# A change to a kernel

A Trainium2 kernel in raw Bass. Each change is traced through the code before it is run; then its result is given, and at the end why.

## The inputs

From the reference program:

~~~python
kernel_name = 'mk_macaron_d1_jaxref_r8_a8f6b9'
_drawn_inputs = setup_inputs
def setup_inputs(seed: int=0):
    np.random.seed(seed)
    _w = jnp.asarray
    def _L0_attn_setup():
        import jax, jax.numpy as jnp
        import numpy as np
        B, L = (2, 512)
        D_MODEL, D_INNER, D_STATE, D_CONV, DT_RANK = (128, 256, 16, 4, 64)
        EPS = 1e-05
        key = jax.random.key(seed)
        ks = jax.random.split(key, 8)
        s = lambda k, shape, scale=0.02: jax.random.normal(k, shape, jnp.float32) * scale
        A_init = jnp.tile(jnp.arange(1, D_STATE + 1, dtype=jnp.float32), (D_INNER, 1))
        return {'x': jax.random.normal(ks[0], (B, L, D_MODEL), jnp.float32), 'W_in': s(ks[1], (D_MODEL, 2 * D_INNER)), 'conv_w': s(ks[2], (D_INNER, D_CONV), 0.2), 'conv_b': jnp.zeros((D_INNER,), jnp.float32), 'W_x': s(ks[3], (D_INNER, DT_RANK + 2 * D_STATE)), 'W_dt': s(ks[4], (DT_RANK, D_INNER), 0.1), 'b_dt': jnp.full((D_INNER,), -4.6, jnp.float32), 'A_log': jnp.log(A_init), 'D_skip': jnp.ones((D_INNER,), jnp.float32), 'W_out': s(ks[5], (D_INNER, D_MODEL)), 'ln_g': jnp.ones((D_MODEL,), jnp.float32), 'ln_b': jnp.zeros((D_MODEL,), jnp.float32)}
    _L0_attn_in = _L0_attn_setup()
    def _L0_ffn_setup():
        import jax, jax.numpy as jnp
        import numpy as np
        B, S, DIM, FFN, E = (4, 256, 128, 512, 8)
        key = jax.random.key(seed)
        k0, k1, k2, k3 = jax.random.split(key, 4)
        scale = 0.02
        return {'hidden_states': jax.random.normal(k0, (B, S, DIM), jnp.float32), 'router_w': jax.random.normal(k1, (DIM, E), jnp.float32) * scale, 'router_b': jnp.zeros((E,), jnp.float32), 'w1': jax.random.normal(k2, (E, DIM, 2 * FFN), jnp.float32) * scale, 'w2': jax.random.normal(k3, (E, FFN, DIM), jnp.float32) * scale}
    _L0_ffn_in = _L0_ffn_setup()
    _d = {'L0_attn_x': _L0_attn_in['x'], 'L0_attn_W_in': _L0_attn_in['W_in'], 'L0_attn_conv_w': _L0_attn_in['conv_w'], 'L0_attn_conv_b': _L0_attn_in['conv_b'], 'L0_attn_W_x': _L0_attn_in['W_x'], 'L0_attn_W_dt': _L0_attn_in['W_dt'], 'L0_attn_b_dt': _L0_attn_in['b_dt'], 'L0_attn_A_log': _L0_attn_in['A_log'], 'L0_attn_D_skip': _L0_attn_in['D_skip'], 'L0_attn_W_out': _L0_attn_in['W_out'], 'L0_attn_ln_g': _L0_attn_in['ln_g'], 'L0_attn_ln_b': _L0_attn_in['ln_b'], 'L0_ffn_router_w': _L0_ffn_in['router_w'], 'L0_ffn_router_b': _L0_ffn_in['router_b'], 'L0_ffn_w1': _L0_ffn_in['w1'], 'L0_ffn_w2': _L0_ffn_in['w2']}
    _x0 = _d['L0_attn_x']
    _d['L0_attn_x'] = jax.random.normal(jax.random.fold_in(jax.random.key(seed), 1), (2, 1024, 128), dtype=_x0.dtype)
    del _x0
    return _d
def setup_inputs(seed=0):
    import zlib
    import numpy as np
    out = dict(_drawn_inputs(seed))
    spreads = {'L0_attn_conv_b': (0.0, 0.1),
     'L0_attn_b_dt': (-4.599999904632568, 0.6),
     'L0_attn_D_skip': (1.0, 0.2),
     'L0_attn_ln_g': (1.0, 0.2),
     'L0_attn_ln_b': (0.0, 0.1),
     'L0_ffn_router_b': (0.0, 0.8)}
    factors = {'L0_attn_W_x': 8.0,
     'L0_attn_W_dt': 8.0,
     'L0_attn_A_log': 8.0,
     'L0_ffn_router_w': 8.0,
     'L0_ffn_w1': 8.0,
     'L0_ffn_w2': 8.0}
    for name, (base, spread) in spreads.items():
        noise = np.random.default_rng([zlib.crc32(name.encode()), seed]).standard_normal(out[name].shape)
        drawn = base * np.exp(spread * noise) if base else spread * noise
        out[name] = jnp.asarray(drawn.astype(out[name].dtype))
    for name, factor in factors.items():
        out[name] = (out[name] * factor).astype(out[name].dtype)
    return out
~~~

## The kernel

This version passes the check below. Parts that the changes do not touch are left out, as marked.

~~~python
from contextlib import ExitStack
import concourse.bass as bass
from concourse import mybir
ALU = mybir.AluOpType
ACT = mybir.ActivationFunctionType
AX = mybir.AxisListType
F32 = mybir.dt.float32
BF16 = mybir.dt.bfloat16
I32 = mybir.dt.int32
U32 = mybir.dt.uint32
P = 128
EPS = 1e-5
GROUP = 4
def macaron_kernel(nc, x_in, W_in, conv_w, conv_b, W_x, W_dt, b_dt, A_log, D_skip, W_out, ln_g, ln_b,
                   router_w, router_b, w1, w2, out):
    B, L, D = x_in.shape
    N = B * L
    NT = N // P
    NG = NT // GROUP
    E = router_w.shape[1]
    F = w2.shape[1]
    FC = F // P
    DI = W_out.shape[0]
    NH = DI // P
    S = A_log.shape[1]
    TAPS = conv_w.shape[1]
    R = W_dt.shape[0]
    BC = R + 2 * S
    CH = 512
    NC = N // CH
    CPB = L // CH
    SLOT_TILES = (N + E * (P - 1)) // P
    PAD = TAPS - 1
    LOG_P = P.bit_length() - 1
    M_LOADS = 9 + 2 * NH
    RW = D + 4
    PROB, RSTD, SHIFT = D, D + 1, D + 2
    XS_RING, AHEAD, YS_RING = 10, 8, 4
# ... lines 39 to 44 stand in the diff
    assert D == P and NH == 2 and E == 8 and 2 * S == 32 and SLOT_TILES % 2 == 1
    with ExitStack() as ctx:
        def sb(name, shape, dt=F32):
            return ctx.enter_context(nc.sbuf_tensor(name, shape, dt))
        def sem(name):
            return ctx.enter_context(nc.semaphore(name))
        token_rows = nc.dram_tensor("token_rows", (N, RW), F32).ap()
        c_rows = nc.dram_tensor("c_rows", (S, N), F32).ap()
        x_rows = nc.dram_tensor("x_rows", (N, D), F32).ap()
        B_diag = nc.dram_tensor("B_diag", (B, S, 2, P * P), F32).ap()
        ident = sb("ident", [P, P])
        centre = sb("centre", [P, P])
        earlier = sb("earlier", [P, P], BF16)
        ones = sb("ones", [P, P], BF16)
        before_less = sb("before_less", [P, P], BF16)
        expert_iota_i = sb("expert_iota_i", [P, NT, E], I32)
        expert_eighth = sb("expert_eighth", [P, NT, E])
        tile_base_i = sb("tile_base_i", [P, SLOT_TILES], I32)
        tile_base = sb("tile_base", [P, SLOT_TILES])
        token_tile_i = sb("token_tile_i", [P, NT], I32)
        token_tile = sb("token_tile", [P, NT], BF16)
        lane_number = sb("lane_number", [P, P, 2], BF16)
        tile_number = sb("tile_number", [P, SLOT_TILES, 2], BF16)
        partition_i = sb("partition_i", [P, 1], I32)
        partition = sb("partition", [P, 1])
        scan_keep = sb("scan_keep", [P, E, NT])
        minus_big = sb("minus_big", [P, E])
        w1_sb = sb("w1_sb", [P, E * 2 * F])
        w2_sb = sb("w2_sb", [P, E * FC * D])
        router_sb = sb("router_sb", [P, E])
        router_c = sb("router_c", [P, E])
        router_b_sb = sb("router_b_sb", [P, E])
        W_in_sb = sb("W_in_sb", [P, 2 * DI])
        W_x_sb = sb("W_x_sb", [P, NH, BC])
        W_dt_sb = sb("W_dt_sb", [BC + 1, DI])
        W_out_sb = sb("W_out_sb", [P, NH, D])
        conv_w_sb = sb("conv_w_sb", [P, NH, TAPS])
        conv_b_sb = sb("conv_b_sb", [P, NH])
        D_skip_sb = sb("D_skip_sb", [P, NH])
        D_diag = sb("D_diag", [P, NH, P])
        A_sb = sb("A_sb", [P, NH, S])
        neg_A = sb("neg_A", [P, NH * S])
        ln_g_sb = sb("ln_g_sb", [P, D])
        ln_b_sb = sb("ln_b_sb", [P, D])
        x_tok = sb("x_tok", [P, NT, RW])
        xn_tok = sb("xn_tok", [P, NT * D])
        xnT = sb("xnT", [P, N])
        stats = sb("stats", [P, NT, 6])
        mean_sum = sb("mean_sum", [P, NT])
        mean_diff = sb("mean_diff", [P, NT])
        spread = sb("spread", [P, NT])
        std = sb("std", [P, NT])
        var_sb = sb("var_sb", [P, NT])
        eps_sb = sb("eps_sb", [P, 1])
        rstd_try = sb("rstd_try", [P, NT])
# ... lines 100 to 103 left out
        rstd, shift = x_tok[:, :, RSTD], x_tok[:, :, SHIFT]
# ... lines 105 to 134 left out
        assert (C_RING + HC_RING + CPB) * L == E * 2 * F and CPB == B == NH == 2
        phase = sb("phase", [P, NH * B * (PAD + L) + 16 * CH])
# ... lines 137 to 150 left out
        xs_sb, xsn_sb, xsT_sb, w1_tile, gate_sb, u_sb, ys_sb, lanes, tiles1, tiles2 = carve(
            (P, XS_RING, RW), (P, NORM_RING, D), (P, TURN_RING, P), (P, W1_RING, 2 * F), (P, 2, F), (P, U_RING, F),
            (P, YS_RING, D),
# ... lines 154 to 157 left out
        xc_pre, _, soft_early = carve(
            (P, NH, B, PAD + L), (P, (8 + SCALED_RING) * CPB * CH - NH * B * (PAD + L)), (P, CPB, NH, CH))
# ... lines 160 to 173 left out
        B_cols = sb("B_cols", [P, NT, S])
        psum = ctx.enter_context(nc.psum_tensor("psum", [P, 8, 512], F32))
        loaded_x = [sem(f"loaded_x{g}") for g in range(NG)]
        loaded_small = sem("loaded_small")
        loaded_w = [sem("loaded_w_early"), sem("loaded_w_rest")]
        experts_landed = sem("experts_landed")
# ... lines 180 to 189 left out
        def ffn_sems(tag, n):
# ... lines 191 to 197 left out
            f["xs_loaded"], f["xs_before"] = xs_loaded, xs_before
# ... lines 199 to 201 left out
        xs_loaded = [sem(f"xs_loaded{k}") for k in range(XS_RING)]
        ys_stored = [sem(f"ys_stored{k}") for k in range(YS_RING)]
        x_back = [sem(f"x_back{g}") for g in range(NG)]
        FF = [ffn_sems("ffn0", 0), ffn_sems("ffn1", 1)]
        FF[0].update({n: sem(f"ffn0_{n}") for n in ("router_psum", "router_ready")})
        M = {n: sem(f"m_{n}") for n in (
            "A_exp", "neg_A_ready", "pads_clear", "xc_psum", "z_psum", "xc_pre_ready", "silu_z_ready",
            "conv_step", "xc_ready", "proj_psum", "dtxT_dve", "hC_last", "v_psum", "soft_abs_ready", "soft_exp_ready",
            "soft_ln_ready", "round_ready", "dve_err_ready", "dve_log_ready", "dt_ready",
            "dtx_ready", "lifted", "bc_ready", "x_plus_b", "dtxT_psum", "dtxT_ready", "B_cols_psum", "B_cols_ready",
            "scaled_ready", "dBx_psum", "dA_ready", "scan_done", "hC_ready", "summed", "yz_ready", "yzT_psum", "yzT_ready", "o_psum",
            "w1_again", "W_centred", "o_squared", "o_std_ready", "o_scaled", "x_ready")}
        M["zeros_ready"], M["diag_clear"] = sem("m_zeros_ready"), sem("m_diag_clear")
        M["diag_stored"] = [sem(f"m_diag_stored{b}") for b in range(B)]
        M["diag_loaded"] = [sem(f"m_diag_loaded{r}") for r in range(DIAG_RING)]
        M["c_stored"] = [sem(f"m_c_stored{b}") for b in range(B)]
        M["C_loaded"] = [sem(f"m_C_loaded{r}") for r in range(C_RING)]
        M["norm"] = {**norm_sems("m"), "xnT_psum": sem("m_xnT_psum"), "xnT_ready": sem("m_xnT_ready")}
        def x_row(j):
            return x_tok[:, j, 0:D]
        def norm_variance(dve, s, src, arrives, tiles):
            for j in range(tiles.start, tiles.stop):
                if arrives and j % GROUP == 0:
                    signal, count = arrives[j // GROUP]
# ... lines 226 to 228 left out
        def norm_spread(dve, s, last, tiles):
# ... lines 230 to 234 left out
            chain(dve, nc.vector.scalar_tensor_tensor(out=diff, in0=diff, scalar=D / 4.0, in1=diff, op0=ALU.mult,
# ... lines 236 to 241 left out
        def norm_rstd(dve, s, tiles, turn):
            fix, guess, variance = rstd_fix[:, tiles], rstd_try[:, tiles], var_sb[:, tiles]
            dve.wait_ge(s["var_ready"], turn)
            nc.vector.tensor_scalar(variance, spread[:, tiles], 1.0 / D, EPS, ALU.mult, ALU.add)
# ... lines 246 to 252 left out
        ALL = slice(0, NT)
# ... lines 254 to 256 left out
        def normalise_vector(s, src, j):
            nc.vector.tensor_scalar(xn_tok[:, j * D:(j + 1) * D], src(j), x_tok[:, j, RSTD:RSTD + 1],
                                    x_tok[:, j, SHIFT:SHIFT + 1], ALU.mult, ALU.add).then_inc(s["xn_even"], 1)
        def normalise_scalar(s, src, j):
            nc.scalar.activation(xn_tok[:, j * D:(j + 1) * D], src(j), ACT.Identity, bias=x_tok[:, j, SHIFT:SHIFT + 1],
                                 scale=x_tok[:, j, RSTD:RSTD + 1]).then_inc(s["xn_odd"], 1)
        def deviation(act, s, tiles=ALL, turn=1):
            act.wait_ge(s["var_ready"], turn)
            nc.scalar.activation(std[:, tiles], spread[:, tiles], ACT.Sqrt, bias=eps_sb[:, 0:1], scale=1.0 / D
# ... lines 266 to 277 left out
        by_token = "(j p) d -> p j d"
        def wait_scattered(sp, f):
            for k in range(YS_RING):
                sp.wait_ge(f["ys_stored"][k], f["ys_before"][k] + 16 * ((SLOT_TILES - 1 - k) // YS_RING + 1))
        def store_rows(sp, f):
            sp.wait_ge(f["row_ready"], 1)
            for g in range(0, NG, 2):
                store_group(nc.sync, f, g)
        def store_group(engine, f, g):
            engine.dma_start(token_rows[g * CH:(g + 1) * CH, :].rearrange(by_token, p=P),
                             x_tok[:, g * GROUP:(g + 1) * GROUP, :]).then_inc(f["row_stored"], 16)
        def ys_bank(t):
            return psum[:, 6 - t % 2, 0:D]
        def xsT_bank(t):
            return psum[:, 7 - 3 * (t % 2), 0:P]
        def ffn_gpsimd(pool, f, into):
            def gather(t):
# ... lines 295 to 298 left out
                nc.gpsimd.indirect_dma_start(xs_sb[:, t % XS_RING, :], None, token_rows,
                                             bass.IndirectOffsetOnAxis(ap=token_row[:, t:t + 1], axis=0)
                                             ).then_inc(f["xs_loaded"][t % XS_RING], 16)
# ... lines 302 to 305 left out
            pool.wait_ge(f["row_stored"], 16 * NG)
# ... lines 307 to 313 left out
        def ffn_vector(dve, f, arrives):
# ... lines 315 to 338 left out
            nc.vector.tensor_scalar(x_tok[:, :, PROB], expo_sum[:], 0.5, None, ALU.mult).then_inc(f["row_ready"], 1)
# ... lines 340 to 365 left out
            for g in range(NG):
                pairs = slice(g * GROUP // 2, (g + 1) * GROUP // 2)
                nc.vector.tensor_tensor(at_lane[:, pairs], by_pairs(slot_parts[:, 1, g * GROUP:(g + 1) * GROUP], P),
                                        lane_number[:].unsqueeze(1).broadcast_to([P, GROUP // 2, P, 2]),
                                        ALU.is_equal).then_inc(f["at_lane_ready"], 1)
            first, rest = slice(0, FULL), slice(FULL, SLOT_TILES)
            again = slice(0, SLOT_TILES - FULL)
# ... lines 373 to 395 left out
            def pick(t):
                e = nc.vector.value_load(tile_expert[0:1, t:t + 1], min_val=0, max_val=E - 1)
                if arrives:
                    dve.wait_ge(experts_landed, e + 1)
# ... lines 400 to 410 left out
            def give(t):
                dve.wait_ge(f["ys_psum"], t + 1)
                dve.wait_ge(f["xs_loaded"][t % XS_RING], f["xs_before"][t % XS_RING] + 16 * (t // XS_RING + 1))
                if t >= YS_RING:
                    dve.wait_ge(f["ys_stored"][t % YS_RING], f["ys_before"][t % YS_RING] + 16 * (t // YS_RING))
                nc.vector.scalar_tensor_tensor(out=ys_sb[:, t % YS_RING, :], in0=ys_bank(t),
                                               scalar=xs_sb[:, t % XS_RING, PROB:PROB + 1],
                                               in1=xs_sb[:, t % XS_RING, 0:D], op0=ALU.mult, op1=ALU.add
# ... lines 419 to 434 left out
        def ffn_scalar(act, f, centred):
# ... lines 436 to 439 left out
            for g in range(NG):
                act.wait_ge(f["xT_psum"], g + 1)
                nc.scalar.copy(xnT[:, g * CH:(g + 1) * CH], psum[:, g, :]).then_inc(f["xT_ready"], 1)
# ... lines 443 to 450 left out
            for g in range(1, NG, 2):
                store_group(nc.scalar, f, g)
            def norm(t):
                act.wait_ge(f["xs_loaded"][t % XS_RING], f["xs_before"][t % XS_RING] + 16 * (t // XS_RING + 1))
# ... lines 455 to 457 left out
                nc.scalar.activation(xsn_sb[:, t % NORM_RING, :], xs[:, 0:D], ACT.Identity, bias=xs[:, SHIFT:SHIFT + 1],
# ... lines 459 to 481 left out
        def ffn_tensor(pe, f, arrives):
# ... lines 483 to 487 left out
            def turn_x(g):
                if arrives:
                    pe.wait_ge(arrives[g], 16)
                else:
                    pe.wait_ge(M["x_ready"], GROUP * (g + 1))
                for k in range(GROUP):
                    last = nc.tensor.transpose(psum[:, g, k * P:(k + 1) * P], x_row(g * GROUP + k), ident[:])
                last.then_inc(f["xT_psum"], 1)
            def score(g):
# ... lines 497 to 499 left out
                for j in range(g * GROUP, (g + 1) * GROUP):
# ... lines 501 to 525 left out
            for j in range(NT):
                pe.wait_ge(f["at_lane_ready"], j // GROUP + 1)
# ... lines 528 to 535 left out
            pe.wait_ge(f["token_row_ready"], 1)
            keep_warm(11, 0)
            pe.wait_ge(f["tile_expert_ready"], 1)
            def turn(t):
                pe.wait_ge(f["xsn_ready"], t + 1)
                if t >= 2:
                    pe.wait_ge(f["xsT_ready"], t - 1)
                nc.tensor.transpose(xsT_bank(t), xsn_sb[:, t % NORM_RING, :], ident[:]).then_inc(f["xsT_psum"], 1)
            def hidden(t, part):
                k = t % 2
                if part == 0:
                    pe.wait_ge(f["xsT_ready"], t + 1)
                    pe.wait_ge(f["w1_ready"], t + 1)
                if t >= 2:
                    pe.wait_ge(f["u_ready" if part else "gate_ready"], t - 1)
                for c in range(FC):
                    last = nc.tensor.matmul(psum[:, 2 * k + part, c * P:(c + 1) * P],
                                            w1_tile[:, t % W1_RING, part * F + c * P:part * F + (c + 1) * P],
                                            xsT_sb[:, t % TURN_RING, :], start=True, stop=True)
                last.then_inc(f["h_g" if part else "h_a"], 1)
            def down(t):
                e = nc.tensor.value_load(tile_expert[0:1, t:t + 1], min_val=0, max_val=E - 1)
                pe.wait_ge(f["u_ready"], t + 1)
                if t >= 2:
                    pe.wait_ge(f["ys_ready"], t - 1)
                for c in range(FC):
                    last = nc.tensor.matmul(ys_bank(t), u_sb[:, t % U_RING, c * P:(c + 1) * P],
                                            w2_sb[:, ds(e * (FC * D) + c * D, D)], start=(c == 0), stop=(c == FC - 1))
                last.then_inc(f["ys_psum"], 1)
            turn(0)
            for t in range(SLOT_TILES - 1):
                hidden(t, 0)
                if not t:
                    turn(1)
                hidden(t, 1)
                if t + 2 < SLOT_TILES:
                    turn(t + 2)
                if t >= LAG:
                    down(t - LAG)
            hidden(SLOT_TILES - 1, 0)
            down(SLOT_TILES - 3)
            hidden(SLOT_TILES - 1, 1)
            down(SLOT_TILES - 2)
            down(SLOT_TILES - 1)
        with nc.Block(no_gpsimd_drain=True) as block:
            @block.sync
            def _(sp):
                sp.dma_start(router_sb[:], router_w).then_inc(loaded_small, 16)
                sp.dma_start(router_b_sb[:], router_b.partition_broadcast(P)).then_inc(loaded_small, 16)
                for g in range(NG):
                    sp.dma_start(x_tok[:, g * GROUP:(g + 1) * GROUP, 0:D],
                                 x_in.rearrange("b l d -> (b l) d")[g * CH:(g + 1) * CH, :].rearrange(by_token, p=P)
                                 ).then_inc(loaded_x[g], 16)
                for e in range(E):
                    if e == EARLY_EXPERTS:
# ... lines 591 to 603 stand in the diff
                        (W_x_sb[:], W_x.rearrange("(h p) r -> p h r", p=P)),
                        (conv_w_sb[:], conv_w.rearrange("(h p) k -> p h k", p=P)),
                        (A_sb[:], A_log.rearrange("(h p) s -> p h s", p=P)),
                        *((t[:, h:h + 1], v[h * P:(h + 1) * P].unsqueeze(1)) for h in range(NH)
# ... lines 608 to 619 stand in the diff
                nc.gpsimd.affine_select(out=ident[:], in_=ident[:], compare_op=ALU.not_equal, fill=1.0, base=0,
                                        pattern=[[-1, P]], channel_multiplier=1).then_inc(ident_ready, 1)
                pool.wait_ge(ident_ready, 1)
                nc.gpsimd.tensor_scalar(centre[:], ident[:], -1.0 / D, None, ALU.add).then_inc(centre_ready, 1)
                nc.gpsimd.memset(x_tok[:, :, SHIFT + 1:RW], 0.0)
                nc.gpsimd.memset(eps_sb[:], EPS)
                pool_chain(pool, nc.gpsimd.memset(ones[:], 1.0))
                pool_chain(pool, nc.gpsimd.affine_select(out=earlier[:], in_=ones[:], compare_op=ALU.is_ge,
                                                         fill=0.0, base=-1, pattern=[[1, P]],
                                                         channel_multiplier=-1))
                pool_chain(pool, nc.gpsimd.tensor_tensor(before_less[:], earlier[:], ones[:], ALU.subtract))
                nc.gpsimd.iota(expert_iota_i[:], [[0, NT], [1, E]], base=0, channel_multiplier=0)
                nc.gpsimd.iota(tile_base_i[:], [[P, SLOT_TILES]], base=0, channel_multiplier=0)
                lane_number_i = dt[:, 1, 0:2 * P].bitcast(I32).rearrange("p (m k) -> p m k", k=2)
                tile_number_i = dt[:, 0, 0:2 * SLOT_TILES].bitcast(I32).rearrange("p (t k) -> p t k", k=2)
                nc.gpsimd.iota(lane_number_i, [[1, P], [0, 2]], base=0, channel_multiplier=0)
                nc.gpsimd.iota(tile_number_i, [[1, SLOT_TILES], [0, 2]], base=0, channel_multiplier=0)
                nc.gpsimd.iota(token_tile_i[:], [[P, NT]], base=0, channel_multiplier=0)
                pool_chain(pool, nc.gpsimd.iota(partition_i[:], [[0, 1]], base=0, channel_multiplier=1))
                nc.gpsimd.tensor_copy(lane_number[:], lane_number_i)
                nc.gpsimd.tensor_copy(tile_number[:], tile_number_i)
                nc.gpsimd.tensor_copy(tile_base[:], tile_base_i[:])
                nc.gpsimd.tensor_copy(token_tile[:], token_tile_i[:])
                nc.gpsimd.tensor_copy(partition[:], partition_i[:])
                pool_chain(pool, nc.gpsimd.tensor_copy(expert_eighth[:], expert_iota_i[:]))
                nc.gpsimd.tensor_scalar(expert_eighth[:], expert_eighth[:], 1.0 / E, None, ALU.mult)
                nc.gpsimd.memset(minus_big[:], -BIG)
                pool_chain(pool, nc.gpsimd.memset(scan_keep[:], 1.0))
                nc.gpsimd.memset(scan_keep[:, :, 0:1], 0.0).then_inc(consts_ready, 1)
                nc.gpsimd.memset(dt[:, 0, :], 0.0).then_inc(M["zeros_ready"], 1)
                ffn_gpsimd(pool, FF[0], x_rows)
            @block.vector
            def _(dve):
                landed = [(loaded_x[g], 16) for g in range(NG)]
                norm_statistics(dve, FF[0], x_row, landed)
                ffn_vector(dve, FF[0], landed)
            @block.scalar
            def _(act):
                ffn_scalar(act, FF[0], True)
            @block.tensor
            def _(pe):
                pe.wait_ge(ident_ready, 1)
                keep_warm(8, 4)
                ffn_tensor(pe, FF[0], loaded_x)
        chunk = [slice(c * CH, (c + 1) * CH) for c in range(NC)]
        batch = [slice(b * L, (b + 1) * L) for b in range(B)]
        def two_banks(at):
            return psum[:, at:at + 2, :].rearrange("p k t -> p (k t)")
        SLOTS = 2
        dBx_bank = [two_banks(2 * (1 - slot)) for slot in range(SLOTS)]
        Y_AT = 2 * SLOTS
        y_bank = [two_banks(Y_AT + 2 * q) for q in range(CPB)]
        yzT = xc
        yzT_bank = [dBx_bank[0], dBx_bank[0], y_bank[0], y_bank[1]]
        O_PARTS = [(0, GROUP), (GROUP, GROUP), (2 * GROUP, GROUP), (3 * GROUP, 2), (NT - 2, 2)]
        def o_rows(j, count=1):
            bank = Y_AT + 1 if j >= NT - 2 else j // GROUP
            return psum[:, bank, j % GROUP * D:(j % GROUP + count) * D]
        SKIP_BEHIND = range(8, 8 + 2 * TB, 2)
        LAST = 2
        UNITS = [(b, s, h) for b in range(B) for s in range(S) for h in range(NH)]
        PAIRS = [(b, s) for b in range(B) for s in range(S)]
        K = len(UNITS)
        KB = K // B
        def centre_W_out(dve):
            chain(dve, nc.vector.tensor_reduce(W_mean[:], W_out_sb[:], AX.X, ALU.add))
            chain(dve, nc.vector.tensor_scalar(W_mean[:], W_mean[:], 1.0 / D, None, ALU.mult))
            nc.vector.tensor_tensor(W_out_sb[:], W_out_sb[:], W_mean[:].unsqueeze(2).broadcast_to([P, NH, D]),
                                    ALU.subtract).then_inc(M["W_centred"], 1)
        EARLY_STATES = 3
        def diagonal(b, states, t):
            first = B_diag[b, states.start, t, 0:1]
            return bass.AP(first.tensor, first.offset, [[P + 1, P], [2 * P * P, states.stop - states.start], [1, 1]])
        def recurrence_sync(sp):
            def store_C(b):
                for c in range(b * CPB, (b + 1) * CPB):
                    sp.wait_ge(M["bc_ready"], c + 1)
                    sp.dma_start(c_rows[:, chunk[c]], proj_sb[R + S:BC, c, :]).then_inc(M["c_stored"][b], 16)
            def store_diagonals(b, states):
                sp.wait_ge(M["B_cols_ready"], b + 1)
                for t in range(DIAG_TILES):
                    sp.dma_start(diagonal(b, states, t), B_cols[:, b * TB + ACT_TILES + t, states],
                                 allow_slow_non_contiguous=True).then_inc(M["diag_stored"][b], 16)
            def load_diagonals(j):
                b, s = PAIRS[j]
                stores = 1 if b or s < EARLY_STATES else 2
                sp.wait_ge(M["diag_stored"][b], 16 * DIAG_TILES * stores)
                if j == 2:
                    sp.wait_ge(M["dtxT_psum"], CPB)
                if j >= DIAG_RING:
                    sp.wait_ge(M["dBx_psum"], NH * (j - DIAG_RING + 1))
                sp.dma_start(diag[j % DIAG_RING], B_diag[b, s].rearrange("j (p n) -> p j n", p=P)
                             ).then_inc(M["diag_loaded"][j % DIAG_RING], 16)
            store_C(0)
            sp.wait_ge(M["diag_clear"], 16 * 2 * B)
            store_diagonals(0, slice(0, EARLY_STATES))
            store_C(1)
            for j, (b, s) in enumerate(PAIRS):
                if j == EARLY_STATES:
                    store_diagonals(0, slice(EARLY_STATES, S))
                    store_diagonals(1, slice(0, S))
                load_diagonals(j)
                if s == 0:
                    sp.wait_ge(M["c_stored"][b], 16 * CPB)
                if j >= C_RING:
                    sp.wait_ge(M["hC_ready"], NH * (j - C_RING + 1))
                sp.dma_start(C_sb[:, j % C_RING, :], c_rows[s, batch[b]].partition_broadcast(P)
                             ).then_inc(M["C_loaded"][j % C_RING], 16)
            sp.wait_ge(M["hC_last"], LAST)
            sp.wait_ge(M["summed"], K)
            for e in range(E):
                sp.dma_start(w1_sb[:, e * 2 * F:(e + 1) * 2 * F], w1[e]).then_inc(M["w1_again"], 16)
        def recurrence_gpsimd(pool):
            for k, (b, s, h) in enumerate(UNITS[:K - LAST]):
                j = k // NH
                pool.wait_ge(M["C_loaded"][j % C_RING], 16 * (j // C_RING + 1))
                pool.wait_ge(M["scan_done"], k + 1)
                if k >= HC_RING:
                    pool.wait_ge(M["summed"], k - HC_RING + 1)
                nc.gpsimd.tensor_tensor(hC[:, k % HC_RING, :], H[:, k % H_RING, :], C_sb[:, j % C_RING, :],
                                        ALU.mult).then_inc(M["hC_ready"], 1)
            pool.wait_ge(M["hC_last"], LAST)
            for b in range(B):
                rows = x_tok[:, batch_tiles[b], 0:D]
                nc.gpsimd.tensor_tensor(rows, rows, ln_b_sb[:].unsqueeze(1).broadcast_to([P, TB, D]),
                                        ALU.add).then_inc(M["x_plus_b"], 1)
            pool.wait_ge(M["x_plus_b"], B)
        def soft(c):
            return soft_early[:, c] if c < CPB else soft_late[:, c - CPB]
        def rounded(c):
            nc.vector.wait_ge(M["soft_exp_ready"], c + 1)
            nc.vector.tensor_scalar(log_err[:, c], soft(c), 1.0, -1.0, ALU.add, ALU.add).then_inc(M["round_ready"], 1)
        def lifted(c):
            nc.scalar.wait_ge(M["soft_exp_ready"], c + 1)
            nc.scalar.activation(log_err[:, c], soft(c), ACT.Identity, bias=1.0).then_inc(M["lifted"], 1)
        def times_x(engine, c):
            engine.tensor_tensor(soft(c), dt[:, :, chunk[c]], xc[:, :, chunk[c]], ALU.mult
                                    ).then_inc(M["dtx_ready"], 1)
        def exponential(c):
            nc.scalar.wait_ge(M["soft_abs_ready"], c + 1)
# ... lines 760 to 765 stand in the diff
            nc.scalar.copy(dtxT[:, c * GROUP:(c + 1) * GROUP, :].rearrange("p j m -> p (j m)"), turned
                           ).then_inc(M["dtxT_ready"], 1)
        def hold_B(b, turned):
            nc.scalar.wait_ge(M["B_cols_psum"], b + 1)
            nc.scalar.copy(B_cols[:, b * TB:(b + 1) * TB, :],
                           turned[:, 0:TB * 2 * S].rearrange("p (j r) -> p j r", r=2 * S)[:, :, 0:S]
                           ).then_inc(M["B_cols_ready"], 1)
        def turn_B(b, turned):
            nc.tensor.wait_ge(M["bc_ready"], CPB * (b + 1))
            for j in range(TB):
                c, q = divmod(b * TB + j, GROUP)
                last = nc.tensor.transpose(turned[:, j * 2 * S:(j + 1) * 2 * S],
                                           proj_sb[R:BC, c, q * P:(q + 1) * P], ident[R:BC, R:BC])
            last.then_inc(M["B_cols_psum"], 1)
        def turn_dtx(c, turned):
            nc.tensor.wait_ge(M["dtx_ready"], c + 1)
            for j in range(GROUP):
                for h in range(NH):
                    at = (j * NH + h) * P
                    last = nc.tensor.transpose(turned[:, at:at + P], soft(c)[:, h, j * P:(j + 1) * P], ident[:])
            last.then_inc(M["dtxT_psum"], 1)
        def recurrence_vector(dve):
            def gate(g):
                b, q = divmod(g, CPB)
                dve.wait_ge(M["summed"], KB * (b + 1))
                rows = silu_z[:, g * GROUP:(g + 1) * GROUP, :].rearrange("p j m -> p (j m)")
                nc.vector.tensor_tensor(rows, y_bank[q], rows, ALU.mult).then_inc(M["yz_ready"], 1)
            for k in range(K):
                dve.wait_ge(M["dBx_psum"], k + 1)
                dve.wait_ge(M["dA_ready"], k + 1)
                if k >= H_RING:
                    dve.wait_ge(M["hC_ready"], k - H_RING + 1)
                nc.vector.tensor_tensor_scan(H[:, k % H_RING, :], dA[:, k % DECAY_RING, :], dBx_bank[k % SLOTS], 0.0,
                                             ALU.mult, ALU.add).then_inc(M["scan_done"], 1)
                b, at = divmod(k, KB)
                if b and at == 2:
                    for q in range(CPB):
                        gate((b - 1) * CPB + q)
                if k == 1:
                    dve.wait_ge(M["dtxT_psum"], CPB + 1)
                    nc.vector.tensor_copy(dtxT[:, CPB * GROUP:(CPB + 1) * GROUP, :].rearrange("p j m -> p (j m)"),
                                          turned_bank[CPB]).then_inc(M["dtxT_dve"], 1)
            dve.wait_ge(M["C_loaded"][(len(PAIRS) - 1) % C_RING], 16 * ((len(PAIRS) - 1) // C_RING + 1))
            for k in range(K - LAST, K):
                dve.wait_ge(M["scan_done"], k + 1)
                dve.wait_ge(M["summed"], k - HC_RING + 1)
                nc.vector.tensor_tensor(hC[:, k % HC_RING, :], H[:, k % H_RING, :],
                                        C_sb[:, (len(PAIRS) - 1) % C_RING, :], ALU.mult).then_inc(M["hC_last"], 1)
            for q in range(CPB):
                gate((B - 1) * CPB + q)
            def scale_part(part):
                first, count = O_PARTS[part]
                dve.wait_ge(M["o_squared"], first + count)
                rows = xn_tok[:, first * D:(first + count) * D].rearrange("p (j d) -> p j d", d=D)
                nc.vector.tensor_tensor(rows, o_rows(first, count).rearrange("p (j d) -> p j d", d=D),
                                        ln_g_sb[:].unsqueeze(1).broadcast_to([P, count, D]), ALU.mult
                                        ).then_inc(M["o_scaled"], 1)
            def rstd_of_o(b):
                tiles = batch_tiles[b]
                fix, guess, variance = rstd_fix[:, tiles], rstd_try[:, tiles], var_sb[:, tiles]
                nc.vector.tensor_scalar(variance, o_sum[:, tiles], 1.0 / D, EPS, ALU.mult, ALU.add)
# ... lines 827 to 833 left out
            def add_rows(b):
                dve.wait_ge(M["x_plus_b"], b + 1)
                dve.wait_ge(M["o_scaled"], 2 if b == 0 else len(O_PARTS))
                for j in range(b * TB, (b + 1) * TB):
                    nc.vector.scalar_tensor_tensor(out=x_row(j), in0=xn_tok[:, j * D:(j + 1) * D],
# ... lines 839 to 849 left out
            row_stats(range(0, GROUP))
            scale_part(2)
            row_stats(range(GROUP, TB))
# ... lines 853 to 856 left out
            norm_spread(dve, FF[1], row_stats(range(TB, NT)), ALL)
            norm_rstd(dve, FF[1], ALL, 1)
            ffn_vector(dve, FF[1], None)
        def recurrence_scalar(act):
            def scale(j, tiles=range(ACT_TILES)):
                b, s = PAIRS[j]
                if b and not s:
                    act.wait_ge(M["dtxT_ready"], NC - 1)
                    act.wait_ge(M["dtxT_dve"], 1)
                    act.wait_ge(M["B_cols_ready"], B)
# ... lines 867 to 872 left out
            def decay(k):
# ... lines 874 to 878 left out
                nc.scalar.activation(dA[:, k % DECAY_RING, :], dt[:, h, batch[b]], ACT.Exp,
                                     scale=neg_A[:, h * S + s:h * S + s + 1]).then_inc(M["dA_ready"], 1)
            def hold_yzT(g):
                act.wait_ge(M["yzT_psum"], g + 1)
                nc.scalar.copy(yzT[:, :, chunk[g]].rearrange("p h (j t) -> p j h t", t=P),
                               yzT_bank[g].rearrange("p (j h t) -> p j h t", j=GROUP, h=NH)
                               ).then_inc(M["yzT_ready"], 1)
            def squares(part):
                first, count = O_PARTS[part]
                act.wait_ge(M["o_psum"], part + 1)
                for j in range(first, first + count):
                    nc.scalar.activation(dt[:, 0, j * D:(j + 1) * D], o_rows(j), ACT.Square,
                                         accum_out=o_sum[:, j:j + 1]).then_inc(M["o_squared"], 1)
            def o_deviation(b):
                act.wait_ge(M["o_squared"], TB * (b + 1))
                nc.scalar.activation(std[:, batch_tiles[b]], o_sum[:, batch_tiles[b]], ACT.Sqrt, bias=eps_sb[:, 0:1],
                                     scale=1.0 / D).then_inc(M["o_std_ready"], 1)
# ... lines 896 to 924 left out
            ffn_scalar(act, FF[1], False)
        def recurrence_tensor(pe):
# ... lines 927 to 964 left out
            def turn_yz(g):
# ... lines 966 to 970 left out
                for j in range(GROUP):
                    for h in range(NH):
                        at = (j * NH + h) * P
                        last = nc.tensor.transpose(yzT_bank[g][:, at:at + P], silu_z[:, g * GROUP + j, h * P:(h + 1) * P],
                                                   ident[:])
                last.then_inc(M["yzT_psum"], 1)
            def project(c):
                pe.wait_ge(M["yzT_ready"], c + 1)
                if not c:
                    pe.wait_ge(M["W_centred"], 1)
                    pe.wait_ge(M["scan_done"], K)
                for j in range(c * GROUP, (c + 1) * GROUP):
                    for h in range(NH):
                        mm = nc.tensor.matmul(o_rows(j), yzT[:, h, j * P:(j + 1) * P], W_out_sb[:, h, :],
                                              start=(h == 0), stop=(h == NH - 1))
                    if any(j + 1 == first + count for first, count in O_PARTS):
                        mm.then_inc(M["o_psum"], 1)
            pe.wait_ge(M["dt_ready"], 1)
            keep_warm(4, 2)
            turn_dtx(0, turned_bank[0])
            pe.wait_ge(M["dt_ready"], 2)
            keep_warm(4, 4)
            turn_dtx(1, turned_bank[1])
            pe.wait_ge(M["dtxT_ready"], 1)
            turn_B(1, B_bank[1])
            keep_warm(12, 3)
            pe.wait_ge(M["B_cols_ready"], B)
            inject(0)
            pe.wait_ge(M["dt_ready"], 4)
            inject(1)
            turn_dtx(2, turned_bank[2])
            for k in range(K):
                if k + SLOTS < K and k != KB + 2:
                    inject(k + SLOTS)
                if k == KB + 1:
                    inject(k + 1 + SLOTS)
                if k == 0:
                    pe.wait_ge(M["dtxT_ready"], 2)
                    turn_dtx(3, turned_bank[3])
                if k == 1:
                    pe.wait_ge(M["dtxT_ready"], NC - 1)
                    pe.wait_ge(M["dtxT_dve"], 1)
                if k == K - LAST - 1:
                    turn_yz(0)
                if k == K - LAST:
                    turn_yz(1)
                if k >= 1:
                    add(k - 1)
                    if (k - 1) % KB in SKIP_BEHIND:
                        skip((k - 1) // KB, SKIP_BEHIND.index((k - 1) % KB))
            add(K - 1)
            project(0)
            project(1)
            turn_yz(2)
            turn_yz(3)
            project(2)
            project(3)
            ffn_tensor(pe, FF[1], None)
        v_banks = [psum[:, 2 * ((c + 1) % NC):2 * ((c + 1) % NC) + NH, :] for c in range(NC)]
        B_bank = [psum[:, 1, :], psum[:, 2, :]]
        turned_bank = [v_banks[c].rearrange("p h t -> p (h t)") for c in (0, 1, 2, 1)]
        XN_VECTOR, XN_SCALAR = (0, 2, 3, 5, 7), (1, 4, 6)
        HALF = NT // B
        batch_tiles = [slice(b * HALF, (b + 1) * HALF) for b in range(B)]
# ... lines 1035 to 1050 stand in the diff
                pool.wait_ge(M["pads_clear"], 2)
                pool.wait_ge(M["z_psum"], NC)
                nc.gpsimd.memset(proj_sb[BC:BC + 1, :, :], 1.0).then_inc(M["pads_clear"], 1)
                pool.wait_ge(M["pads_clear"], 3)
                for c in range(CPB, NC):
                    pool.wait_ge(M["dt_ready"], c + 1)
                    times_x(nc.gpsimd, c)
                recurrence_gpsimd(pool)
                ffn_gpsimd(pool, FF[1], out.rearrange("b l d -> (b l) d"))
            @block.vector
            def _(dve):
                dve.wait_ge(loaded_m, 16 * M_LOADS)
                centre_W_out(dve)
                landed = [(x_back[g], 16) for g in range(NG)]
                norm_variance(dve, M["norm"], x_row, landed, batch_tiles[0])
                norm_rstd(dve, M["norm"], batch_tiles[0], 1)
                norm_shift(M["norm"], batch_tiles[0])
                dve.wait_ge(M["norm"]["shift_ready"], 1)
                for j in XN_VECTOR:
                    normalise_vector(M["norm"], x_row, j)
                norm_variance(dve, M["norm"], x_row, landed, batch_tiles[1])
                norm_rstd(dve, M["norm"], batch_tiles[1], 2)
                norm_shift(M["norm"], batch_tiles[1])
                dve.wait_ge(M["pads_clear"], 2)
                for c in range(NC):
                    b, q = divmod(c, CPB)
                    for tap in range(TAPS):
                        for h in range(NH):
                            shifted = xc_pre[:, h, b, q * CH + tap:q * CH + tap + CH]
                            w = conv_w_sb[:, h, tap:tap + 1]
                            if tap == 0:
                                dve.wait_ge(M["xc_pre_ready"], NH * c + h + 1)
                                step = nc.vector.tensor_scalar(xc[:, h, chunk[c]], shifted, w, conv_b_sb[:, h:h + 1],
                                                               ALU.mult, ALU.add)
                            else:
                                dve.wait_ge(M["conv_step"], NH * (TAPS * c + tap - 1) + h + 1)
                                step = nc.vector.scalar_tensor_tensor(
                                    out=xc[:, h, chunk[c]], in0=shifted, scalar=w, in1=xc[:, h, chunk[c]],
                                    op0=ALU.mult, op1=ALU.add)
                            step.then_inc(M["conv_step"], 1)
                def error(c):
                    dve.wait_ge(M["round_ready"], c + 1)
                    nc.vector.tensor_tensor(log_err[:, c], soft(c), log_err[:, c], ALU.subtract
                                            ).then_inc(M["dve_err_ready"], 1)
                def error_below(c):
                    dve.wait_ge(M["lifted"], c - CPB + 1)
                    nc.vector.scalar_tensor_tensor(out=log_err[:, c], in0=log_err[:, c], scalar=-1.0, in1=soft(c),
                                                   op0=ALU.add, op1=ALU.subtract).then_inc(M["dve_err_ready"], 1)
                def give_back(c):
                    dve.wait_ge(M["soft_ln_ready"], c + 1)
                    dve.wait_ge(M["dve_err_ready"], c + 1)
                    nc.vector.tensor_tensor(dt[:, :, chunk[c]], dt[:, :, chunk[c]], log_err[:, c],
                                            ALU.add if c < CPB else ALU.subtract).then_inc(M["dve_log_ready"], 1)
                def delta(c):
                    dve.wait_ge(M["dve_log_ready"], c + 1)
# ... lines 1106 to 1130 left out
            def _(act):
                act.wait_ge(loaded_m, 16 * M_LOADS)
                def evacuate(g):
                    act.wait_ge(M["norm"]["xnT_psum"], g + 1)
                    nc.scalar.copy(xnT[:, g * CH:(g + 1) * CH], psum[:, NG + g, :]).then_inc(M["norm"]["xnT_ready"], 1)
                def hold(c, halves=1):
                    b, q = divmod(c, CPB)
                    each = NH // halves
                    for h in range(0, NH, each):
                        act.wait_ge(M["xc_psum"], NH * c + h + each)
                        nc.scalar.copy(xc_pre[:, h:h + each, b, PAD + q * CH:PAD + (q + 1) * CH],
                                       psum[:, 2 * (c % 2) + h:2 * (c % 2) + h + each, :]
                                       ).then_inc(M["xc_pre_ready"], each)
                def silu_gate(c):
                    act.wait_ge(M["z_psum"], c + 1)
                    nc.scalar.activation(silu_z[:, c * GROUP:(c + 1) * GROUP, :].rearrange("p j m -> p (j m)"),
                                         two_banks(NG + 2 * (c % 2)),
# ... lines 1148 to 1207 left out
            def _(pe):
                pe.wait_ge(loaded_m, 16 * M_LOADS)
                keep_warm(16, 0)
                def turn_xn(g):
                    pe.wait_ge(M["norm"]["xn_even"], sum(j < (g + 1) * GROUP for j in XN_VECTOR))
                    pe.wait_ge(M["norm"]["xn_odd"], sum(j < (g + 1) * GROUP for j in (*XN_SCALAR, *range(HALF, NT))))
                    for k in range(GROUP):
                        j = g * GROUP + k
                        last = nc.tensor.transpose(psum[:, NG + g, k * P:(k + 1) * P], xn_tok[:, j * D:(j + 1) * D],
# ... lines 1217 to 1225 left out
                def gates(c):
# ... lines 1227 to 1229 left out
                    for j in range(GROUP):
                        tile = c * GROUP + j
                        mm = nc.tensor.matmul(psum[:, NG + 2 * (c % 2) + j // 2, j % 2 * DI:(j % 2 + 1) * DI],
# ... lines 1233 to 1299 left out
~~~

## The check

Each version is built for the chip and then run in the instruction-level simulator with its race detector on. The run must end, and the outputs must be finite and agree with the reference within bounds. A version can fail by a data race, a semaphore race, a deadlock, NaN or inf, wrong values, a read of memory that it has not written, or a refusal by the build. The simulator fills memory that was never written with NaN and refuses most reads of bytes that still belong to an earlier tile.

## Change 1, to the kernel above

~~~diff
--- before.py
+++ after.py
@@ -39,6 +39,7 @@
     W1_RING, NORM_RING, TURN_RING, U_RING = 3, 4, 3, 3
     LAG = 2
     EARLY_EXPERTS = 5
+    LATE_BEHIND = (2, 5, 8)
     FULL = N // P
     BIG = float(1 << 30)
     ds = bass.ds
@@ -591,13 +592,17 @@
                         store_rows(sp, FF[0])
                         sp.wait_ge(loaded_w[0], 32 * EARLY_EXPERTS)
                         sp.sem_inc(experts_landed, EARLY_EXPERTS)
-                        sp.wait_ge(xs_loaded[2], 16)
+                    if e > EARLY_EXPERTS:
+                        sp.wait_ge(loaded_w[1], 32 * (e - EARLY_EXPERTS))
+                        sp.sem_inc(experts_landed, 1)
+                    if e >= EARLY_EXPERTS:
+                        sp.wait_ge(xs_loaded[LATE_BEHIND[e - EARLY_EXPERTS]], 16)
                     half = loaded_w[e >= EARLY_EXPERTS]
                     sp.dma_start(w1_sb[:, e * 2 * F:(e + 1) * 2 * F], w1[e]).then_inc(half, 16)
                     sp.dma_start(w2_sb[:, e * FC * D:(e + 1) * FC * D].rearrange("p (c d) -> p c d", c=FC),
                                  w2[e].rearrange("(c p) d -> p c d", p=P)).then_inc(half, 16)
                 sp.wait_ge(loaded_w[1], 32 * (E - EARLY_EXPERTS))
-                sp.sem_inc(experts_landed, E - EARLY_EXPERTS)
+                sp.sem_inc(experts_landed, 1)
                 for dst, src in (
                         (W_in_sb[:], W_in), (W_dt_sb[0:R, :], W_dt), (W_dt_sb[BC:BC + 1, :], b_dt.unsqueeze(0)),
                         (W_out_sb[:], W_out.rearrange("(h p) d -> p h d", p=P)),
@@ -608,12 +613,11 @@
                           for t, v in ((conv_b_sb, conv_b), (D_skip_sb, D_skip))),
                         (ln_g_sb[:], ln_g.partition_broadcast(P)), (ln_b_sb[:], ln_b.partition_broadcast(P))):
                     sp.dma_start(dst, src).then_inc(loaded_m, 16)
-                sp.wait_ge(M["zeros_ready"], 1)
-                for b in range(B):
-                    for half in range(2):
-                        states = slice(half * S // 2, (half + 1) * S // 2)
-                        sp.dma_start(B_diag[b, states].rearrange("s j (p n) -> (s j p) n", p=P).rearrange(
-                            "(p r) n -> p (r n)", p=P), dt[:, 0, :]).then_inc(M["diag_clear"], 16)
+                wait_scattered(sp, FF[0])
+                for g in range(NG):
+                    sp.dma_start(x_tok[:, g * GROUP:(g + 1) * GROUP, 0:D],
+                                 x_rows[g * CH:(g + 1) * CH, :].rearrange(by_token, p=P)
+                                 ).then_inc(x_back[g], 16)
             @block.gpsimd
             def _(pool):
                 pool_chain(pool, nc.gpsimd.memset(ident[:], 0.0))
@@ -760,6 +764,8 @@
             nc.scalar.activation(soft(c), soft(c), ACT.Exp, scale=-1.0).then_inc(M["soft_exp_ready"], 1)
         def logarithm(c):
             nc.scalar.wait_ge(M["soft_exp_ready"], c + 1)
+            if c == 0:
+                nc.scalar.wait_ge(M["diag_clear"], 16 * 2 * B)
             nc.scalar.activation(dt[:, :, chunk[c]], soft(c), ACT.Ln, bias=1.0).then_inc(M["soft_ln_ready"], 1)
         def hold_turned(c, turned):
             nc.scalar.wait_ge(M["dtxT_psum"], c + 1)
@@ -1035,16 +1041,18 @@
         with nc.Block(no_gpsimd_drain=True) as block:
             @block.sync
             def _(sp):
-                wait_scattered(sp, FF[0])
-                for g in range(NG):
-                    sp.dma_start(x_tok[:, g * GROUP:(g + 1) * GROUP, 0:D],
-                                 x_rows[g * CH:(g + 1) * CH, :].rearrange(by_token, p=P)
-                                 ).then_inc(x_back[g], 16)
+                sp.wait_ge(M["zeros_ready"], 1)
+                for b in range(B):
+                    for half in range(2):
+                        states = slice(half * S // 2, (half + 1) * S // 2)
+                        sp.dma_start(B_diag[b, states].rearrange("s j (p n) -> (s j p) n", p=P).rearrange(
+                            "(p r) n -> p (r n)", p=P), dt[:, 0, :]).then_inc(M["diag_clear"], 16)
                 recurrence_sync(sp)
                 store_rows(sp, FF[1])
                 wait_scattered(sp, FF[1])
             @block.gpsimd
             def _(pool):
+                pool.wait_ge(M["zeros_ready"], 1)
                 nc.gpsimd.memset(W_dt_sb[R:BC, :], 0.0).then_inc(M["pads_clear"], 1)
                 pool.wait_ge(M["pads_clear"], 1)
                 nc.gpsimd.memset(xc_pre[:, :, :, 0:PAD], 0.0).then_inc(M["pads_clear"], 1)
~~~

### Trace

1. Hunks in order.
- H1: constant `LATE_BEHIND = (2, 5, 8)`.
- H2: first SP stream. Experts 5 to 7 are issued one at a time. Touches `loaded_w[1]`, `experts_landed`, `xs_loaded[2/5/8]`, `w1_sb`, `w2_sb`.
- H3: the `B_diag` clear leaves block 1. `wait_scattered(FF[0])` and the `x_rows` to `x_tok` reload (`x_back[g]`) take its place.
- H4: `logarithm(0)` waits `diag_clear` ≥ 64 before it writes `dt`.
- H5: block 2 SP gets the `B_diag` clear, which reads `dt[:, 0, :]`.
- H6: block 2 Pool first waits `zeros_ready` ≥ 1.

2. H2 counts, with E = 8 and EARLY_EXPERTS = 5.
- e=5: `loaded_w[0]` ≥ 160, landed becomes 5, wait `xs_loaded[2]` ≥ 16, two DMAs.
- e=6: `loaded_w[1]` ≥ 32, landed 6, wait `xs_loaded[5]`.
- e=7: `loaded_w[1]` ≥ 64, landed 7, wait `xs_loaded[8]`.
- After the loop: ≥ 96, landed 8.

Can a later DMA fill an earlier count? The Trainium skill, DMA: Bandwidth & Descriptors, warns of this for DMAs in flight on one semaphore. Each wait here precedes the next pair's issue, so 32, 64 and 96 each equal everything issued so far. `pick` waits `experts_landed` ≥ e+1, which now means expert e has landed. `down(t)` reads `w2_sb` behind `u_ready`, downstream of that pick.

3. Can the new `xs_loaded` waits deadlock? SLOT_TILES = (2048 + 8·127)//128 = 23, XS_RING = 10, AHEAD = 8. Gathers 5 and 8 fill slots 5 and 8 for the first time, so no slot reuse stands before them. The gather loop lines are left out. Gather 8 is the first beyond AHEAD and may trail tile 0's progress. When SP waits on it, experts 0 to 6 are already released. A cycle would need an early slot tile to belong to expert 7. `router_b` has spread 0.8 against logits of deviation about 0.16·√128 ≈ 1.8, so tokens spread over many experts. The printed lines form no cycle.

4. Can two increments meet `xs_loaded[5]` ≥ 16? The second comes from gather 15 into the same slot, which must follow `give(5)`, itself waiting on the first 16. Slot 8 pairs likewise with gather 18. The value 16 is the first gather's completion.

5. H3: is any reader of `x_tok` still pending when the reload writes columns 0:D in block 1? `wait_scattered` waits, for k=0, 16·(22//4+1) = 96, and for k=3, 16·(19//4+1) = 80. That totals 6+6+6+5 = 23 scatters, so `x_rows` is complete.
- `store_group` reads: scatters follow gathers, which follow `pool.wait_ge(f["row_stored"], 16 * NG)`.
- `turn_x` reads: they precede `turn(t)` on PE and signal `xT_psum`, upstream of routing.
- Norm statistics: upstream of `row_ready`.

All readers come before the scatters. Block 2 consumers still wait `x_back[g]` ≥ 16. The scatters do not depend on SP work after this wait.

6. H5 source. `nc.gpsimd.memset(dt[:, 0, :], 0.0).then_inc(M["zeros_ready"], 1)` writes the zeros, and SP waits for it. Each DMA moves 8·2·128·128 elements = 128 × 2048, equal to N = 2048 per partition. Four DMAs give 64 = `16 * 2 * B`, matching `sp.wait_ge(M["diag_clear"], 16 * 2 * B)` ahead of `store_diagonals`.

7. The read of `dt` now lies in block 2. Which writers could overtake it?
- `logarithm(0)` waits for 64. Later `logarithm(c)` are issued behind that wait on ScalarE, provided 0 is called first. The call order is left out.
- `give_back(c)` waits `soft_ln_ready` ≥ c+1, downstream of it.
- `delta(c)` waits `dve_log_ready`.
- `squares` writes `dt[:, 0, ...]` after `o_psum`, far downstream.
- `rounded`, `lifted`, `error` and `error_below` write `log_err`, and do not themselves wait on `diag_clear`. Whether `log_err` shares bytes with `dt` is decided in lines left out.

`dt` is not in the printed `carve` lists of `phase`, so the FFN ring writes and the `xc_pre` memset show no overlap with the zeros. Among the printed names, only `logarithm(0)` needed the new wait.

8. H4 liveness. The clear depends only on `zeros_ready`, already 1 since block 1, and is SP's first work in block 2. ScalarE's wait is met.

9. Waits that left block 2 SP. `store_C` waits `bc_ready`, which lies downstream of `x_back` and so of the scatters. `C_sb` loads, which per the assert may reuse `w1_sb` bytes, wait `c_stored`, later still. H6 is met at once and orders the Pool memsets after the `dt` memset. No space is added.

10. Weighing. No printed line yields a certain fault. The riskiest new access is the clear's read of `dt[:, 0, :]` against `logarithm`'s write, closed by `nc.scalar.wait_ge(M["diag_clear"], 16 * 2 * B)`. The remaining possibilities are an unseen alias of `dt` (a race) and then a cycle through gather 8. The version is expected to pass.

Verdict before the run: it passes the check (chance of passing: 77 in 100).

### Result

The version passed the check. It also gave the right result on a Trainium2 chip.

## Why change 1 passed

A near version failed with a data race:

~~~text
RaceCondition: Serialization hazard (Pool instruction with Q7 core 4 writing SBUF partitions 64-79 then Pool instruction with Q7 core 0 writing SBUF partitions 64-79): the earlier instruction is Pool instruction #30 and engine Pool is only synchronized with Pool instructions through #29 when the current instruction issues; two Q7 cores both reading, or both writing, the same 16 SBUF partitions at the same time can corrupt data and hang the Pool engine (seen on trn2 hardware). Make the Pool engine wait for the earlier instruction's completion before it issues the current one.
Earlier instruction:
[cut]
~~~

From that version to this one:

~~~diff
--- before.py
+++ after.py
@@ -1053,4 +1053,5 @@
             @block.gpsimd
             def _(pool):
+                pool.wait_ge(M["zeros_ready"], 1)
                 nc.gpsimd.memset(W_dt_sb[R:BC, :], 0.0).then_inc(M["pads_clear"], 1)
                 pool.wait_ge(M["pads_clear"], 1)
~~~

The fragile place is the first Pool instruction of the second block, `nc.gpsimd.memset(W_dt_sb[R:BC, :], 0.0)`, on partitions 64 to 95 (R = 64, BC = 96). The message has core 0 writing partitions 64-79, which fits this memset. The text of the earlier instruction, #30, is cut. The one added line waits on `zeros_ready`, which in the printed lines only `nc.gpsimd.memset(dt[:, 0, :], 0.0)` raises, and the fault is gone, so #30 is that memset, where core 4 writes those partitions.

The rule comes from the message: two Q7 cores must not write the same 16 partitions at once, and here the two tensors differ. The Trainium skill, GPSIMD Engine Reference, says consecutive Pool instructions are no barrier between cores.

Both memsets stand in the original kernel. There `sp.wait_ge(M["zeros_ready"], 1)` sat in the first block, and the block's end likely carried that order to Pool despite `no_gpsimd_drain=True`. The change moves that wait into the second block, where it does not order Pool's first memset. The added `pool.wait_ge(M["zeros_ready"], 1)` restores the order. The near version on a chip: not run.

The trace in hindsight. The counts hold: 23 slot tiles, waits of 96, 96, 96 and 80, and 64 for `diag_clear`.

Step 9 touched the deciding line, saying it "orders the Pool memsets after the `dt` memset", but gave no hazard. It listed only waits leaving the second block and missed `sp.wait_ge(M["zeros_ready"], 1)` leaving the first. Step 10 therefore named another access as riskiest.

Steps 3, 4, 5, 7 and 9 rested on left-out lines or a guess: the gather loop, the routing chain, the `logarithm` call order, aliases of `dt` and `C_sb`. The pass shows no race through such an alias, and no cycle through gather 8 for these inputs.

To carry over. When a wait on a Pool instruction's semaphore moves out of a block that ends with `no_gpsimd_drain=True`, check that the next Pool instruction still waits for that completion, above all if it starts at another partition. Different tensors on the same 16 partitions did not exempt the pair here.
